# A change to a kernel

A Trainium2 kernel in raw Bass. Each change is traced through the code before it is run; then its result is given, and at the end why.

## The inputs

The reference program's inputs, by name, type and shape:

~~~text
x: float32 [16, 256, 512]
ctx_2048: float32 [16, 256, 512]
L0_attn_wq: float32 [512, 2048]
L0_attn_wk: float32 [512, 2048]
L0_attn_wv: float32 [512, 2048]
L0_attn_wo: float32 [2048, 512]
L0_xattn_gamma: float32 []
L0_ffn_router_w: float32 [512, 16]
L0_ffn_router_b: float32 [16]
L0_ffn_expert_w: float32 [512, 512]
L0_ffn_expert_b: float32 [512]
~~~

## The kernel

This version passes the check below. Parts that the changes do not touch are left out, as marked.

~~~python
import concourse.bass as bass
from concourse import mybir
from contextlib import ExitStack
import numpy as np
F32 = mybir.dt.float32
F32R = mybir.dt.float32r
BF16 = mybir.dt.bfloat16
I32 = mybir.dt.int32
ALU = mybir.AluOpType
ACT = mybir.ActivationFunctionType
AX = mybir.AxisListType
P = 128
B, L, D = 16, 256, 512
TILES = B * L // P
TB = L // P
CB = D // P
H, HD = 16, 128
HG = 4
G = H // HG
GW = HG * HD
NCH = 3 * CB + HG
KBLK = 3
XH, XD = 8, 32
XPT = P // XD
# ... lines 25 to 30 left out
CH_Q, CH_K, CH_V, CH_O = 0, CB, 2 * CB, 3 * CB
def attention_stages(nc, x, w_all, rope, xt, x1, ctx_in, ctx_t, gamma, sq, sk, mv2, mv3, x2, x2_at, cst):
    ident, identb, mask = cst["ident"], cst["identb"], cst["mask"]
    ctx = ExitStack()
    with ctx:
        def sb(name, shape, dt):
            return ctx.enter_context(nc.sbuf_tensor(name, shape, dt))
        def pb(name):
            return ctx.enter_context(nc.psum_tensor(name, [P, 512], F32))
        def sem(name):
            return ctx.enter_context(nc.semaphore(name))
        PARTS = 3
        KS = PARTS * XD
        KM = KS + 2
        AHEAD = 6
        RING = 6
        STACKS = 3
        KB = 1024
        bn1 = sb("bn1", [P, 4, 6], F32)
        mv1 = sb("mv1", [P, 4, 2], F32)
        var1 = sb("var1", [P, 4], F32)
        seed1 = sb("seed1", [P, 4], I32)
        half1 = sb("half1", [P, 4], F32)
        rstd1 = sb("rstd1", [P, 4], F32)
        nmx = sb("nmx", [P, 4, TB], F32)
        rsum = sb("rsum", [P, 4, TB], F32)
        rinv = sb("rinv", [P, 4, TB], F32)
        bn = sb("bn2", [P, 4, 6], F32)
        gam = sb("gam", [P, 1], F32)
        rstd2 = sb("rstd2", [P, TILES], F32)
        shift2 = sb("shift2", [P, TILES], F32)
        xnmx = sb("xnmx", [P, 2, XPT * CB], F32)
        xones = sb("xones", [P, XD], F32)
        bn3 = sb("bn3", [P, 6], F32)
# ... lines 65 to 74 stand in the diff
        swp = [at_x2(f"swp{i}", [P, 512], F32, 20 + 2 * i) for i in range(2)]
        qk = [[at_x2(f"{n}t{h}", [P, 2, L], F32, 40 + 8 * k + 2 * h) for h in range(HG)] for k, n in enumerate("qk")]
        pr = at_x2("pr", [P, 4, KBLK * P], F32, 56)
        prt = [at_x2("prt0", [P, KBLK * P], F32, 62)] + [at(f"prt{i}", [P, KBLK * P], F32, 1.5 * (i - 1)) for i in range(1, 4)]
        xio = at("xio", [P, 2, TB, D], F32, 4.5)
        xnt = [at("xnt0", [P, 2, CB, 2, L], F32R, 12.5), at_x2("xnt1", [P, 2, CB, 2, L], F32R, 24)]
        ohi = at("ohi", [P, HG, 512], F32R, 28.5)
        olo = at("olo", [P, HG, 512], F32R, 36.5)
        v_sb = [at(f"v{i}", [P, 4, GW], F32, 44.5 + 8 * i) for i in range(2)]
        whi = at("whi", [P, NCH + CB, 512], F32R, 60.5)
        wlo = at("wlo", [P, NCH + CB, 512], F32R, 100.5)
        osb = [at(f"xosb{i}", [P, D], F32, 4.5 + 2 * i) for i in range(2)]
        rin = at("xrin", [P, D], F32, 8.5)
        onm = at("xonm", [P, D], F32, 10.5)
        cin = at("cin", [P, 3, D], F32, 12.5)
        vt = at("vt", [P, 3, CB, P], F32, 18.5)
# ... lines 91 to 104 stand in the diff
        SC = [pb(f"sc{i}") for i in range(2)]
        TR = pb("tr")
        OB = [pb(f"ob{i}") for i in range(2)]
        s_whi, s_wlo = sem("w_hi"), sem("w_lo")
        s_trig = sem("a_trig")
        s_raw = [sem(f"a_raw{i}") for i in range(4)]
        s_const = sem("a_const")
        s_x, s_xl = [sem(f"a_xp{i}") for i in range(4)], sem("a_xl")
        s_st1, s_step1 = sem("a_st1"), sem("a_step1")
        s_nrm, s_lhi, s_llo = sem("a_nrm"), sem("a_lhi"), sem("a_llo")
        s_xs = [sem(f"a_xs{i}") for i in range(2)]
        s_xn = [sem(f"a_xn{i}") for i in range(2)]
        s_xi, s_xo = sem("a_xi"), sem("a_xo")
        s_blk = sem("a_blk")
        s_mul, s_rot = sem("a_mul"), sem("a_rot")
        s_vev = sem("a_vev")
        s_sc, s_nmx, s_exp = sem("a_sc"), sem("a_nmx"), sem("a_exp")
        s_ri, s_pr = sem("a_ri"), sem("a_pr")
        s_pt, s_pte, s_pv = sem("a_pt"), sem("a_pte"), sem("a_pv")
        s_ohi, s_olo = sem("a_ohi"), sem("a_olo")
        s_x1 = sem("a_x1")
        s_bn = sem("a_bn")
        c_shift = sem("x_shift")
        c_gam, c_step = sem("x_gam"), sem("x_step")
        c_xi = [sem(f"x_xi{i}") for i in range(6)]
# ... lines 130 to 136 stand in the diff
        c_sc, c_mx = sem("x_sc"), sem("x_mx")
        c_mt, c_mhi, c_mlo = sem("x_mt"), sem("x_mhi"), sem("x_mlo")
        c_vt = [sem(f"x_vt{i}") for i in range(3)]
        c_ts, c_exp = sem("x_ts"), sem("x_exp")
        c_pv, c_add, c_su = sem("x_pv"), sem("x_add"), sem("x_su")
        c_oe = sem("x_oe")
        c_log, c_inv, c_new = sem("x_log"), sem("x_inv"), sem("x_new")
        c_on, c_x2, c_bn = sem("x_on"), sem("x_x2"), sem("x_bn")
        block = ctx.enter_context(nc.Block())
        xv = x.rearrange("b (t p) d -> b p t d", p=P)
        PAIRS = B // 2
        UNITS = G * PAIRS
        STEPS = UNITS * 2 * HG
        SLOTS = 16
        TURNS = (4, 6, 8, 10)
        FRAME = [("V", 0, 0), ("V", 0, 1), ("V", 0, 2), ("V", 0, 3), ("Q", 0, 2), ("K", 0, 2), ("O", -1, 0), ("O", -1, 1),
                 ("Q", 0, 3), ("K", 0, 3), ("O", -1, 2), ("O", -1, 3), ("Q", 1, 0), ("K", 1, 0), ("Q", 1, 1), ("K", 1, 1)]
        FIRST, LAST = -8, SLOTS * UNITS + 12
        at, turned, number, place, order = {}, {}, {}, {}, []
        count = {"QK": 0, "V": 0, "O": 0, "L": 0}
        def enter(table, s, kind, u, i):
            table[s] = (kind, u, i)
            number[kind, u, i] = len(order)
# ... lines 160 to 163 left out
        for s in range(FIRST, LAST):
            kind, ahead, i = FRAME[s % SLOTS]
            u = s // SLOTS + ahead
            if 0 <= u < UNITS and s >= -4:
                enter(at, s, kind, u, i)
# ... lines 169 to 172 left out
        def sequence(g, kind, c):
            return NCH * g + 4 * ("QVKO" if g else "QKVO").index(kind) + c
        def weights_at(g, kind):
            return sequence(g, kind, 3) + 1
        def chunk_of(g, kind, c):
            if kind == "Q":
                return (16 if g % 2 else 0) + c
            return {"K": CH_K, "V": CH_V, "O": CH_O}[kind] + c
        def converted(s):
            f, k = s // SLOTS, s % SLOTS
            g = (f + 1) // PAIRS
            if f % PAIRS == PAIRS - 1 and 0 < g < G:
                if k < 4:
                    return [(g, "Q", k)]
                if k < 8:
                    return [(g, "V", k - 4)]
                if k in (10, 11):
                    return [(g, "K", 2 * (k - 10) + i) for i in range(2)]
            g = f // PAIRS
            if f % PAIRS == 0 and 0 <= g < G and k >= 12:
                return [(g, "O", k - 12)]
            return []
        FIRST_WEIGHTS = [(0, kind, c) for kind in "QKV" for c in range(4)]
        def last_use(g, kind):
            if kind == "Q":
                return number["K", PAIRS * (g - 1) - 1, 3] if g > 1 else 0
            u = PAIRS * g - 1
            return number[kind, u, 3] + 1 if g else 0
        cv = ctx_in.rearrange("b (t p) d -> (b t) p d", p=P)
        x1v = x1.rearrange("b p t d -> b t p d")
        X_STEPS = CB * TILES
        X_LAST = CB * (TILES + 2) + 3
        LASTU = UNITS - 1
        TAIL = SLOTS * LASTU
        last_bank = [number["O", LASTU, i] % 3 for i in range(HG)]
        XSC = [SC[0], SC[1], TR]
        XST = [PJ[last_bank[1]], PJ[last_bank[2]]]
        XSU = PJ[last_bank[3]]
        XMX, XOB = OB
# ... lines 212 to 218 stand in the diff
            return xio[:, i // 2, i % 2, :] if p == 0 else raw[:, i, :]
        @block.sync
        def _(sp):
            def load_xn(u):
                sp.wait_ge(s_xs[u % 2], 32 * (PAIRS // 2))
                for b in range(2):
                    sp.dma_start(xnt[u % 2][:, :, :, b, :].bitcast(F32), xt[2 * (u % PAIRS) + b]).then_inc(s_xn[u % 2], 16)
            def store_xn(p):
                sp.wait_ge(s_llo, 4 * p + 4)
                for b in range(2):
                    sp.dma_start(xt[2 * p + b], xnt[p % 2][:, :, :, b, :].bitcast(F32)).then_inc(s_xs[p % 2], 16)
            def load_raw(g, kind, c):
                i = sequence(g, kind, c)
                if i >= 4:
                    sp.wait_ge(s_wlo, i - 3)
                if i in (3 * CB, NCH):
                    sp.wait_ge(s_nrm, 8 if i < NCH else 4 * PAIRS)
                src = w_all[g, {"Q": CH_Q, "K": CH_K, "V": CH_V, "O": CH_O}[kind] + c]
                sp.dma_start(raw[:, i % 4, :], src).then_inc(s_raw[i % 4], 16)
            def load_plain(p):
                if p <= 2:
                    sp.wait_ge(s_wlo, 3 * CB if p == 1 else NCH)
                sp.wait_ge(s_nrm, 4 * p)
                for b in range(2):
                    sp.dma_start(raw[:, 2 * b:2 * b + 2, :], xv[2 * p + b]).then_inc(s_xl, 16)
            def load_xio(u):
                src = xv if u < PAIRS else x1
                for b in range(2):
                    sp.dma_start(xio[:, b, :, :], src[2 * (u % PAIRS) + b]).then_inc(s_xi, 16)
            def store_xio(u):
                sp.wait_ge(s_x1, 4 * u + 4)
                for b in range(2):
                    sp.dma_start(x1[2 * (u % PAIRS) + b], xio[:, b, :, :]).then_inc(s_xo, 16)
            def load_x(m):
                if m == 6:
                    sp.wait_ge(s_xo, 32 * UNITS)
                sp.dma_start(x2[:, m, :], x1v[m // 2, m % 2]).then_inc(c_xi[m % 6], 16)
            def load_context(m):
                if m >= 3:
                    sp.wait_ge(c_klo, m - 2)
                sp.dma_start(cin[:, m % 3, :], cv[m]).then_inc(c_ci[m % 3], 16)
            def load_values(m):
                if m >= 3:
                    sp.wait_ge(c_pv, CB * (m - 2))
# ... lines 263 to 283 stand in the diff
                        rows = slice(c, KS, PARTS)
                        sp.dma_start(qst[m % STACKS][rows, heads, :].bitcast(F32), qv[c // 2][:, heads, :]).then_inc(here, 16)
                        sp.dma_start(kst[m % STACKS][rows, heads, :].bitcast(F32), kv[c % 2][:, heads, :]).then_inc(here, 16)
            def max_rows(m):
                for k, (part, here) in enumerate(((mhi, c_mhi), (mlo, c_mlo))):
                    sp.wait_ge(here, m + 1)
                    row = qst[m % STACKS][KS + k:KS + k + 1, :, :].rearrange("o h (q n) -> o (h q) n", n=P)
                    sp.dma_start(row.bitcast(F32), part[:, :].bitcast(F32)).then_inc(c_row[m % STACKS], 16)
            for i in range(4):
                sp.dma_start(xio[:, i // 2, i % 2, :], xv[i // 2][:, i % 2, :]).then_inc(s_x[i], 16)
            for part in FIRST_WEIGHTS[:4]:
                load_raw(*part)
            sp.dma_start(trig[:, :, :], rope).then_inc(s_trig, 16)
            sp.dma_start(gam[:, :], gamma.rearrange("(a b) -> a b", a=1).broadcast_to([P, 1])).then_inc(c_gam, 16)
            for part in FIRST_WEIGHTS[4:]:
                load_raw(*part)
            load_plain(1)
            store_xn(0)
            for s in range(0, LAST + 1):
                u, k = s // SLOTS, s % SLOTS
                for part in converted(s):
                    load_raw(*part)
                if k == 10 and PAIRS <= u + 2 < UNITS:
                    sp.wait_ge(s_blk, number["K", u, 3] + 1)
                    load_xn(u + 2)
                if k == 12 and 0 < u <= UNITS:
                    store_xio(u - 1)
                    if u < UNITS:
                        sp.wait_ge(s_xo, 32 * u)
                        if u > UNITS - PAIRS:
                            sp.wait_ge(s_bn, 8 * (u - (UNITS - PAIRS)))
                        load_xio(u)
                if k == 13 and u + 1 < PAIRS:
# ... lines 317 to 323 stand in the diff
                        load_x(m)
                        load_context(m)
                    load_x(3)
# ... lines 327 to 344 stand in the diff
                if tile(n + 2):
                    read_stacks(n + 2)
                if tile(n + 3):
                    write_queries(n + 3)
                    write_keys(n + 3)
                if tile(n + 2):
                    load_values(n + 2)
                if tile(n + 4):
                    load_context(n + 4)
                if tile(n + 5):
                    sp.wait_ge(c_qn, n + 2)
                    load_x(n + 5)
                if tile(n + 1):
                    max_rows(n + 1)
            sp.wait_ge(s_xo, 32 * UNITS)
        @block.gpsimd
        def _(pool):
            nc.gpsimd.memset(ident[:, :], 0.0).then_inc(s_const, 1)
            pool.wait_ge(s_const, 1)
            nc.gpsimd.affine_select(out=ident[:, :], in_=ident[:, :], compare_op=ALU.not_equal, fill=1.0, base=0,
                                    pattern=[[-1, P]], channel_multiplier=1).then_inc(s_const, 1)
            def constants():
# ... lines 367 to 378 left out
            def turn_add(kind, u, h):
# ... lines 380 to 383 left out
                nc.gpsimd.tensor_tensor(qk["QK".index(kind)][h][:, :, :].rearrange("p b n -> p (b n)"), rot[r % 2][:, :],
                                        swp[r % 2][:, :], ALU.add).then_inc(s_rot, 1)
# ... lines 386 to 391 left out
            def q_rest(m):
                pool.wait_ge(c_qhi, m + 1)
                nc.gpsimd.tensor_tensor(qp[m % 2][:, 1, :], xnq[:, :], qp[m % 2][:, 0, :].bitcast(F32),
                                        ALU.subtract).then_inc(c_qlo, 1)
            def k_rest(m):
                pool.wait_ge(c_khi, m + 1)
                nc.gpsimd.tensor_tensor(kp[m % 2][:, 1, :], cin[:, m % 3, :], kp[m % 2][:, 0, :].bitcast(F32),
                                        ALU.subtract).then_inc(c_klo, 1)
            def pair_sum(n, k):
                s = CB * n + 2 * k
                a, b = xprt[s % RING], xprt[(s + 1) % RING]
                pool.wait_ge(c_pv, s + 1)
                for h in range(XPT):
                    pool.wait_ge(c_exp, 4 * (s + 1) + h + 1)
                    nc.gpsimd.tensor_tensor(a[:, h, :], a[:, h, :], b[:, h, :], ALU.add).then_inc(c_add, 1)
            def x_residual(n):
                pool.wait_ge(c_on, n + 1)
                nc.gpsimd.tensor_tensor(x2[:, n, :], onm[:, :], x2[:, n, :], ALU.add).then_inc(c_x2, 1)
            def row_of_ones(i):
                nc.gpsimd.memset(kst[i][KS:KM, :, :].bitcast(F32), 1.0).then_inc(c_ones, 1)
                pool.wait_ge(c_ones, i + 2)
            for part in FIRST_WEIGHTS[:8]:
                w_rest(*part)
            constants()
            for s in range(-3, LAST + 1):
                if s - 1 in at and at[s - 1][0] in "QK":
                    turn_add(*at[s - 1])
                if s < 1:
# ... lines 420 to 439 stand in the diff
                if tile(n + 3):
                    k_rest(n + 3)
                if tile(n):
                    pair_sum(n, 0)
                if tile(n - 2):
                    x_residual(n - 2)
                if tile(n + 4):
                    q_rest(n + 4)
        @block.tensor
        def _(pe):
            def bank_free(n):
                if n >= 3:
                    kind = order[n - 3][0]
                    done = place[order[n - 3]] + 1
                    if kind in "QK":
                        pe.wait_ge(s_mul, done)
                    elif kind == "V":
                        pe.wait_ge(s_vev, done)
                    elif kind == "L":
                        pe.wait_ge(s_llo, done)
                    else:
                        pe.wait_ge(s_x1, done)
            def projection(kind, u, i):
                n, g = number[kind, u, i], u // PAIRS
# ... lines 464 to 471 left out
                for c in range(CB):
                    w = chunk_of(g, kind, c)
                    for xpart, wpart in ((0, whi), (0, wlo), (1, whi)):
                        moving = xn[:, xpart, c, :, :].rearrange("p b n -> p (b n)")
                        if kind == "V":
# ... lines 477 to 482 left out
                last.then_inc(s_blk, 1)
            def turn(p, i):
                n, r = number["L", p, i], place["L", p, i]
# ... lines 486 to 489 left out
                last.then_inc(s_blk, 1)
            def out_projection(u, i):
                n, g = number["O", u, i], u // PAIRS
                pe.wait_ge(s_olo, HG * u + HG)
# ... lines 494 to 496 left out
                for h in range(HG):
                    for k, (o, w) in enumerate(((ohi, whi), (ohi, wlo), (olo, whi))):
                        last = nc.tensor.matmul(PJ[n % 3][:, :], o[:, h, tok], w[:, CH_O + h, :],
                                                start=(h == 0 and k == 0), stop=(h == HG - 1 and k == 2))
                last.then_inc(s_blk, 1)
            def scores(a):
                u, h, b = a // 8, a % 8 // 2, a % 2
                pe.wait_ge(s_rot, place["K", u, h] + 1)
                if a >= 2:
                    pe.wait_ge(s_exp, 2 * a - 2)
                bank, qT, kT = SC[a % 2], qk[0][h][:, b, :], qk[1][h][:, b, :]
# ... lines 508 to 519 left out
            def weigh(a):
                u, h, b = a // 8, a % 8 // 2, a % 2
                pe.wait_ge(s_pte, a + 1)
                pe.wait_ge(s_vev, place["V", u, 2 * b + 1] + 1)
# ... lines 524 to 530 left out
            def x_scores(g, q):
                m, h = g // CB, g % CB
                if h % 2 == 0 and q == 0:
                    pe.wait_ge(c_st[m % STACKS][h // 2], 16 * 2 * PARTS * (m // STACKS + 1))
# ... lines 535 to 540 left out
                nc.tensor.matmul(XSC[(4 * g + q) % 3][:, :], qst[m % STACKS][0:KS, h, q * P:(q + 1) * P],
                                 kst[m % STACKS][0:KS, h, :], start=True, stop=True).then_inc(c_sc, 1)
            def transposed_scores(s, h):
                n, c = s // CB, s % CB
                if c == 0 and h == 0:
                    pe.wait_ge(c_row[n % STACKS], 32 * (n // STACKS + 1))
                if 4 * s + h >= 2:
                    pe.wait_ge(c_exp, 4 * s + h - 1)
                else:
                    pe.wait_ge(s_x1, 4 * LASTU + 2 + h)
                nc.tensor.matmul(XST[h % 2][:, :], kst[n % STACKS][0:KM, h, c * P:(c + 1) * P],
                                 qst[n % STACKS][0:KM, h, :], start=True, stop=True).then_inc(c_ts, 1)
            def x_weigh(s):
# ... lines 554 to 558 left out
                for h in range(XPT):
# ... lines 560 to 563 left out
            def sums(n, k):
                pe.wait_ge(c_add, XPT * (2 * n + k + 1))
                if k == 0:
                    pe.wait_ge(c_on, n)
                if n == 0 and k == 0:
                    pe.wait_ge(s_x1, 4 * UNITS)
                for h in range(XPT):
# ... lines 571 to 574 left out
            def max_transposes(n):
                pe.wait_ge(c_mx, 16 * n + 16)
                pe.wait_ge(c_mlo, n)
                if n == 0:
                    pe.wait_ge(s_olo, HG * LASTU + 3)
                nc.tensor.transpose(XMX[0:XPT * CB, 0:P], xnmx[:, n % 2, :], ident[:, :]).then_inc(c_mt, 1)
            pe.wait_ge(s_const, 2)
            for s in range(FIRST, LAST):
# ... lines 583 to 590 left out
                if s in at:
                    kind, u, i = at[s]
# ... lines 593 to 598 left out
                if s == TAIL + MAX_AT:
                    max_transposes(0)
                for k in range(*SCORES_AT.get(s - TAIL, (0, 0))):
                    x_scores(k // 4, k % 4)
            pe.wait_ge(c_ones, STACKS + 1)
            for s in range(X_LAST):
                for i in range(XPT):
# ... lines 606 to 618 left out
        def _(act):
            nc.scalar.preload_act_table_set("natural_log_exp_and_others")
            act.wait_ge(c_gam, 16)
            def v_evac(u, i):
                act.wait_ge(s_blk, number["V", u, i] + 1)
                if u >= 2:
                    act.wait_ge(s_pv, 8 * (u - 1))
                nc.scalar.activation(v_sb[u % 2][:, i, :], PJ[number["V", u, i] % 3][:, :], ACT.Copy).then_inc(s_vev, 1)
# ... lines 627 to 639 left out
            def o_round(u, h):
                act.wait_ge(s_pv, 8 * u + 2 * h + 2)
                if u:
                    act.wait_ge(s_blk, number["O", u - 1, 3] + 1)
                nc.scalar.activation(ohi[:, h, :], OB[h % 2][:, :], ACT.Copy).then_inc(s_ohi, 1)
            def w_round(g, kind, c):
                i = sequence(g, kind, c)
                act.wait_ge(s_raw[i % 4], 16 * (i // 4 + 1))
                act.wait_ge(s_blk, last_use(g, kind))
                nc.scalar.activation(whi[:, chunk_of(g, kind, c), :], raw[:, i % 4, :], ACT.Copy).then_inc(s_whi, 1)
            def l_round(p, i):
                n, tok = number["L", p, i], slice(i % 2 * P, (i % 2 + 1) * P)
                act.wait_ge(s_blk, n + 1)
                if p >= 2:
                    act.wait_ge(s_xs[p % 2], 32 * (p // 2))
                nc.scalar.activation(xnt[p % 2][:, 0, :, i // 2, tok], PJ[n % 3][:, :].rearrange("p (c n) -> p c n", c=CB),
                                     ACT.Copy).then_inc(s_lhi, 1)
            def x_normed(m):
                act.wait_ge(c_shift, 1 if m < ROOTS else 2)
                act.wait_ge(c_xi[m % 6], 16 * (m // 6 + 1))
                act.wait_ge(c_qlo, m)
                nc.scalar.activation(xnq[:, :], x2[:, m, :], ACT.Identity, scale=rstd2[:, m:m + 1],
                                     bias=shift2[:, m:m + 1]).then_inc(c_qn, 1)
# ... lines 663 to 674 stand in the diff
                if h == 0 and s >= RING:
                    old = s - RING
                    act.wait_ge(c_pv, old + 1)
                    if old % 2 == 0:
                        act.wait_ge(c_su, old // 2 + 1)
                    else:
                        act.wait_ge(c_add, XPT * (old // 2 + 1))
                nc.scalar.activation(xprt[s % RING][:, h, :], XST[h % 2][:, :], ACT.Exp).then_inc(c_exp, 1)
            def output_evac(n):
                act.wait_ge(c_pv, CB * n + CB)
                if n >= 2:
                    act.wait_ge(c_on, n - 1)
                if n == 0:
                    act.wait_ge(s_xo, 32 * UNITS)
                    act.wait_ge(s_bn, 2 * TILES)
                nc.scalar.activation(osb[n % 2][:, :], XOB[:, :], ACT.Copy, scale=gam[:, 0:1]).then_inc(c_oe, 1)
            def log_of_sums(n):
                act.wait_ge(c_su, 2 * n + 2)
                act.wait_ge(c_new, 2 * n)
                nc.scalar.activation(rin[:, :], XSU[:, :], ACT.Ln).then_inc(c_log, 1)
            def inverse_of_sums(n):
                act.wait_ge(c_log, n + 1)
                nc.scalar.activation(rin[:, :], rin[:, :], ACT.Exp, scale=-1.0).then_inc(c_inv, 1)
            def max_round(n):
                act.wait_ge(c_mt, n + 1)
                if n >= 1:
                    act.wait_ge(c_row[(n - 1) % STACKS], 32 * ((n - 1) // STACKS + 1))
                nc.scalar.activation(mhi[:, :], XMX[0:XPT * CB, 0:P], ACT.Copy).then_inc(c_mhi, 1)
            X_WORK = {(0, 0): ((k_round, 3),), (0, 2): ((output_evac, -1),), (1, 1): ((x_normed, 4),), (1, 3): ((q_round, 4),),
                    (2, 2): ((max_round, 1),), (3, 0): ((log_of_sums, -1),), (3, 1): ((inverse_of_sums, -1),)}
            for s in range(FIRST, LAST + 1):
                if s - 1 in turned:
                    l_round(*turned[s - 1][1:])
                if s < -2:
                    for k in range(2 * (s - FIRST), 2 * (s - FIRST) + 2):
                        w_round(*FIRST_WEIGHTS[k])
                if s - 1 in at and at[s - 1][0] == "V":
                    v_evac(*at[s - 1][1:])
                for ahead, h in ROUND_AT.get(s % SLOTS, ()):
                    if 0 <= s // SLOTS + ahead < UNITS:
                        o_round(s // SLOTS + ahead, h)
                if s % 2 and 0 <= (s - 3) // 2 < STEPS:
                    pt_evac((s - 3) // 2)
                if s % 2 == 0 and 0 <= s // 2 < STEPS:
# ... lines 719 to 731 stand in the diff
                    max_round(0)
            for s in range(X_LAST):
                n, c = s // CB, s % CB
                for h in range(XPT):
                    if s < X_STEPS:
                        x_exps(s, h)
                    for do, d in X_WORK.get((c, h), ()):
                        if tile(n + d):
                            do(n + d)
        @block.vector
        def _(dve):
            half = HD // 2
            def rope_mul(kind, u, h):
                r, n, q = place[kind, u, h], number[kind, u, h], 2 * "QK".index(kind)
                dve.wait_ge(s_blk, n + 1)
                if r >= 2:
                    dve.wait_ge(s_rot, r - 1)
                bank = PJ[n % 3][:, :].rearrange("p (b n) -> p b n", b=2)
                ro = rot[r % 2][:, :].rearrange("p (b n) -> p b n", b=2)
                sw = swp[r % 2][:, :].rearrange("p (b n) -> p b n", b=2)
                def table(rows, k):
                    return trig[rows, k, :].unsqueeze(1).broadcast_to([rows.stop - rows.start, 2, L])
                top, low = slice(0, half), slice(half, HD)
# ... lines 755 to 757 left out
            def residual(u, i):
                if u:
                    dve.wait_ge(s_xi, 32 * u)
                n = number["O", u, i]
                dve.wait_ge(s_blk, n + 1)
                row = xio[:, i // 2, i % 2, :]
                nc.vector.tensor_tensor(row, PJ[n % 3][:, :], row, ALU.add).then_inc(s_x1, 1)
                if u >= UNITS - PAIRS:
                    k = 4 * (u - (UNITS - PAIRS)) + i
# ... lines 767 to 784 left out
            def o_rest(u, h):
                dve.wait_ge(s_ohi, HG * u + h + 1)
# ... lines 787 to 802 left out
            def plain_rstd(p):
                dve.wait_ge(s_st1, 8 * p + 8)
                step(nc.vector.tensor_scalar(var1[:, :], mv1[:, :, 1], EPS, None, ALU.add))
                step(nc.vector.tensor_scalar(seed1[:, :], var1[:, :].bitcast(I32), 1, None, ALU.logical_shift_right))
                step(nc.vector.tensor_scalar(rstd1[:, :].bitcast(I32), seed1[:, :], -1.0, float(0x5f3759df),
# ... lines 808 to 812 left out
            def normed(p, i):
                r = 4 * p + i
                if r >= 2:
                    dve.wait_ge(s_blk, number["L", (r - 2) // 4, (r - 2) % 4] + 1)
                nc.vector.tensor_scalar(xn[:, r % 2, :], plain(p, i), mv1[:, i, 0:1], rstd1[:, i:i + 1],
                                        ALU.subtract, ALU.mult).then_inc(s_nrm, 1)
            def l_rest(p, i):
                n, tok = number["L", p, i], slice(i % 2 * P, (i % 2 + 1) * P)
# ... lines 821 to 828 left out
            def roots(t):
                x_step(nc.vector.tensor_scalar(var2[:, t], mv2[:, t, 1], EPS, None, ALU.add))
                x_step(nc.vector.tensor_scalar(seed2[:, t], var2[:, t].bitcast(I32), 1, None, ALU.logical_shift_right))
                x_step(nc.vector.tensor_scalar(rstd2[:, t].bitcast(I32), seed2[:, t], -1.0, float(0x5f3759df),
                                               ALU.mult, ALU.add))
                for _ in range(4):
                    x_step(nc.vector.scalar_tensor_tensor(half2[:, t], rstd2[:, t], -0.5, rstd2[:, t], ALU.mult, ALU.mult))
                    x_step(nc.vector.tensor_tensor(half2[:, t], half2[:, t], var2[:, t], ALU.mult))
                    x_step(nc.vector.scalar_tensor_tensor(rstd2[:, t], half2[:, t], 1.5, rstd2[:, t], ALU.add, ALU.mult))
# ... lines 838 to 848 left out
            def max_rest(n):
                dve.wait_ge(c_mhi, n + 1)
                nc.vector.tensor_tensor(mlo[:, :], XMX[0:XPT * CB, 0:P], mhi[:, :].bitcast(F32),
# ... lines 852 to 877 left out
            for s in range(FIRST - 1, LAST + 1):
                if s == -3:
                    dve.wait_ge(s_trig, 16)
                if s - 1 in at:
                    kind, u, i = at[s - 1]
                    if kind in "QK":
                        rope_mul(kind, u, i)
                    elif kind == "O":
                        residual(u, i)
                for ahead, h in REST_AT.get(s % SLOTS, ()):
                    if 0 <= s // SLOTS + ahead < UNITS:
                        o_rest(s // SLOTS + ahead, h)
                if s % 2 == 0 and 0 <= s // 2 < STEPS:
                    maxima(s // 2)
                if s % 2 and 0 <= (s - 1) // 2 < STEPS:
                    normalise((s - 1) // 2)
                u, k = s // SLOTS, s % SLOTS
                if 0 <= u < PAIRS - 1 and k in (1, 2):
                    for i in (2 * k - 2, 2 * k - 1):
                        plain_stats(u + 1, i)
                    if k == 2:
                        plain_rstd(u + 1)
                if s + 1 in turned:
# ... lines 901 to 908 stand in the diff
                    maximum(k // 4, k % 4)
                if s == TAIL + MAX_AT + 1:
                    max_rest(0)
            dve.wait_ge(s_bn, 2 * TILES)
            for s in range(X_LAST):
                n, c = s // CB, s % CB
                if s == 2 * CB:
                    roots(slice(ROOTS, TILES))
                for q in range(XPT):
                    if s + AHEAD < X_STEPS:
                        maximum(s + AHEAD, q)
                    for do, d in X_WORK.get((c, q), ()):
                        if tile(n + d):
                            do(n + d)
            dve.wait_ge(c_bn, 2 * TILES)
def expert_mix(nc, router_w, router_b, expert_w, expert_b, mv3, x2, out, cst):
    ident, tri, ones = cst["ident"], cst["tri"], cst["ones"]
    ctx = ExitStack()
    with ctx:
        def sb(name, shape, dt):
            return ctx.enter_context(nc.sbuf_tensor(name, shape, dt))
        def pb(name):
            return ctx.enter_context(nc.psum_tensor(name, [P, 512], F32))
        def sem(name):
            return ctx.enter_context(nc.semaphore(name))
        BITS = 30
        GROUPS = TILES // CB
# ... lines 936 to 939 left out
        z = nc.alloc_sbuf_tensor_at("fz", [P, GROUPS, CB, 512], F32, offset=spot_of_hi)
        lo = sb("flo", [P, LORING, CB, 512], F32R)
        ew = sb("ew", [P, CB, D], F32)
        ewp = [sb(f"ewp{i}", [P, CB, D], F32R) for i in range(2)]
# ... lines 944 to 947 left out
        eb = sb("eb", [P, D], F32)
        ebp = sb("ebp", [P, D], F32R)
        pick = sb("fpick", [P, P], F32R)
        rb = sb("rb", [E, 1], F32)
        var = sb("var3", [P, TILES], F32)
        rstd = sb("rstd3", [P, TILES], F32)
        half = sb("half3", [P, TILES], F32)
        seed = sb("seed3", [P, TILES], I32)
        xn = sb("xn3", [P, 2, D], F32)
# ... lines 957 to 962 left out
        cand = sb("cand", [P, 2], I32)
        add = sb("add", [P, 1], I32)
        bits = sb("bits", [P, BITS + 1], I32)
# ... lines 966 to 968 left out
        same = sb("same", [P, P], F32)
        before = sb("before", [P, P], F32)
# ... lines 971 to 1001 left out
        def z_after(n):
            return min(EARLY, max(0, (n - 5) * EARLY // (TILES - 2)))
        @block.sync
        def _(sp):
# ... lines 1006 to 1008 left out
            sp.dma_start(eb[:, :], expert_b.rearrange("(a n) -> a n", a=1).broadcast_to([P, D])).then_inc(s_b, 16)
# ... lines 1010 to 1035 left out
        def _(pe):
# ... lines 1037 to 1079 left out
            for n in range(TILES + 3):
                if n < TILES:
# ... lines 1082 to 1097 left out
            work = [part for n in range(EARLY, TILES) for part in late(n)]
# ... lines 1099 to 1135 left out
        def _(act):
# ... lines 1137 to 1151 left out
            for n in range(TILES + 3):
                if n < TILES:
# ... lines 1154 to 1165 left out
            for n in range(EARLY, TILES):
# ... lines 1167 to 1171 left out
        def _(dve):
# ... lines 1173 to 1178 left out
            step(nc.vector.tensor_scalar(seed[:, :], var[:, :].bitcast(I32), 1, None, ALU.logical_shift_right))
            step(nc.vector.tensor_scalar(rstd[:, :].bitcast(I32), seed[:, :], -1.0, float(0x5f3759df), ALU.mult, ALU.add))
# ... lines 1181 to 1226 left out
            for n in range(TILES + 3):
                if n + 2 < TILES:
                    normed(n + 2)
                if n < TILES:
# ... lines 1231 to 1258 left out
            nc.vector.tensor_scalar(taken, pt, edge, 0.0, ALU.is_gt, ALU.add, accum_out=count[:, 2:3]).then_inc(s_pick, 1)
            nc.vector.tensor_scalar(equal, pt, edge, 0.0, ALU.is_equal, ALU.add, accum_out=count[:, 3:4]).then_inc(s_pick, 1)
            dve.wait_ge(s_tie, 2)
            nc.vector.tensor_scalar(limit[:, 0:1], CN[:, 0:1], -1.0, float(TOPK), ALU.mult, ALU.add).then_inc(s_pick, 1)
            dve.wait_ge(s_pick, 3)
            nc.vector.tensor_tensor(limit[:, 1:2], limit[:, 0:1], CN[:, 2:3], ALU.subtract).then_inc(s_pick, 1)
            dve.wait_ge(s_pick, 4)
            dve.wait_ge(s_rank, 2)
            nc.vector.scalar_tensor_tensor(equal, RK[:, :], limit[:, 1:2], equal, ALU.is_le, ALU.mult).then_inc(s_sel, 1)
            dve.wait_ge(s_sel, 1)
            nc.vector.tensor_tensor(taken, taken, equal, ALU.add).then_inc(s_sel, 1)
            dve.wait_ge(s_sel, 2)
            nc.vector.tensor_tensor(taken, taken, pt, ALU.mult).then_inc(s_sel, 1)
            dve.wait_ge(s_coef, 1)
            nc.vector.tensor_copy(coef[:, :, :].rearrange("p j i -> p i j"),
                                  LB[:, 0:TILES].rearrange("p (i j) -> p i j", i=CB)).then_inc(s_pick, 1)
            dve.wait_ge(s_pick, 5)
            dve.wait_ge(s_ze, EARLY)
            dve.wait_ge(s_zl, TILES - EARLY)
            for n in range(TILES):
                nc.vector.scalar_tensor_tensor(wide(x2[:, n, :]), zview(n), coef[:, n // CB, n % CB:n % CB + 1], wide(x2[:, n, :]),
                                               ALU.mult, ALU.add).then_inc(s_out, 1)
# ... lines 1281 to 1288 stand in the diff
            return ctx.enter_context(nc.sbuf_tensor(name, shape, dt))
        cst = dict(ident=sb("ident", [P, P], F32), identb=sb("identb", [P, P], BF16), mask=sb("mask", [P, P], BF16),
                   ones=sb("ones", [P, P], BF16), tri=sb("tri", [P, P], BF16))
        mv2 = sb("mv2", [P, TILES, 2], F32)
        mv3 = sb("mv3", [P, TILES, 2], F32)
        x2_at = -(-nc.sbuf_base // 32) * 32
        x2 = sb("x2", [P, TILES, D], F32)
        attention_stages(nc, x, w_all, rope, xt, x1, ctx_in, ctx_t, gamma, sq, sk, mv2, mv3, x2, x2_at, cst)
        expert_mix(nc, router_w, router_b, expert_w, expert_b, mv3, x2, out, cst)
def rope_table():
    inv = (1.0 / np.power(np.float32(10000.0), np.arange(0, HD, 2, dtype=np.float32) / np.float32(HD))).astype(np.float32)
    ang = (np.arange(L, dtype=np.float32)[:, None] * inv[None, :]).astype(np.float64).T
    cos, sin = np.cos(ang), np.sin(ang)
    turn, swap = np.concatenate([cos, cos]), np.concatenate([sin, -sin])
    return np.ascontiguousarray(np.stack([SCALE * turn, SCALE * swap, turn, swap], 1).astype(np.float32))
def kernel(**inputs):
    import numpy as _np
    import concourse.bacc as _bacc
    from concourse import mybir as _mybir
    from concourse.bass_utils import run_bass_kernel_spmd as _run
    nc = _bacc.Bacc("TRN2", target_bir_lowering=False, num_devices=1)
    wq, wk, wv, wo = (_np.asarray(inputs[f"L0_attn_w{k}"]) for k in "qkvo")
    proj = [w.reshape(CB, P, G, GW).transpose(2, 0, 1, 3) for w in (wq, wk, wv)]
    w_all = _np.ascontiguousarray(_np.concatenate(proj + [wo.reshape(G, HG, P, D)], axis=1))
    ctx_t = _np.asarray(inputs["ctx_2048"]).reshape(TILES, P, CB, P).transpose(0, 3, 2, 1)
# ... lines 1314 to 1320 left out
    for name, a in feeds.items():
        a = _np.ascontiguousarray(a)
        arrays[f"in_{name}_dram"] = a
        args[name] = nc.dram_tensor(f"in_{name}_dram", a.shape, _mybir.dt.from_np(a.dtype), kind="ExternalInput").ap()
    out = nc.dram_tensor("out_0_dram", (B, L, D), _mybir.dt.float32, kind="ExternalOutput").ap()
# ... lines 1326 to 1328 left out
~~~

## The check

Each version is built for the chip and then run in the instruction-level simulator with its race detector on. The run must end, and the outputs must be finite and agree with the reference within bounds. A version can fail by a data race, a semaphore race, a deadlock, NaN or inf, wrong values, a read of memory that it has not written, or a refusal by the build. The simulator fills memory that was never written with NaN and refuses most reads of bytes that still belong to an earlier tile.

## Change 1, to the kernel above

~~~diff
--- before.py
+++ after.py
@@ -65,10 +65,13 @@
         area = -(-nc.sbuf_base // 32) * 32
         sb("area", [P, 141 * KB // 4 - 128], F32)
         def at_x2(name, shape, dt, kb):
-            return nc.alloc_sbuf_tensor_at(name, shape, dt, offset=x2_at + kb * KB)
+            return nc.alloc_sbuf_tensor_at(name, shape, dt, offset=x2_at + int(kb * KB))
         def at(name, shape, dt, kb):
             return nc.alloc_sbuf_tensor_at(name, shape, dt, offset=area + int(kb * KB))
         raw = at_x2("raw4", [P, 4, 512], F32, 0)
+        var2 = at_x2("var2", [P, TILES], F32, 63.5)
+        seed2 = at_x2("seed2", [P, TILES], I32, 63.625)
+        half2 = at_x2("half2", [P, TILES], F32, 63.75)
         xn = at_x2("xn1", [P, 2, D], F32, 8)
         trig = at_x2("trig", [P, 4, L], F32, 12)
         rot = [at_x2(f"rot{i}", [P, 512], F32, 16 + 2 * i) for i in range(2)]
@@ -91,14 +94,11 @@
         xnq = at("xn2", [P, D], F32, 24.5)
         mhi = at("xmhi", [XPT * CB, P], F32R, 26.5)
         mlo = at("xmlo", [XPT * CB, P], F32R, 27)
-        var2 = at("var2", [P, TILES], F32, 27.5)
-        seed2 = at("seed2", [P, TILES], I32, 27.75)
-        half2 = at("half2", [P, TILES], F32, 28)
-        STACK_AT = (0, CH_V, CH_K)
+        STACK_AT = (CH_V, NCH, CH_K)
         qst = [at(f"qst{i}", [P, XPT, D], F32R, 60.5 + 2 * STACK_AT[i]) for i in range(STACKS)]
         kst = [at(f"kst{i}", [P, XPT, D], F32R, 100.5 + 2 * STACK_AT[i]) for i in range(STACKS)]
-        qp = [at(f"qp{i}", [P, 2, D], F32R, 60.5 + 2 * NCH + 4 * i) for i in range(2)]
-        kp = [at(f"kp{i}", [P, 2, D], F32R, 100.5 + 2 * NCH + 4 * i) for i in range(2)]
+        qp = [at(f"qp{i}", [P, 2, D], F32R, 60.5 + 4 * i) for i in range(2)]
+        kp = [at(f"kp{i}", [P, 2, D], F32R, 100.5 + 4 * i) for i in range(2)]
         RING_AT = (60.5 + 2 * CH_O, 100.5 + 2 * CH_O, 28.5, 36.5, 44.5, 52.5)
         xprt = [at(f"xprt{i}", [P, XPT, D], F32, RING_AT[i]) for i in range(RING)]
         PJ = [pb(f"pj{i}") for i in range(3)]
@@ -130,7 +130,7 @@
         c_ci = [sem(f"x_ci{i}") for i in range(3)]
         c_qn, c_qhi, c_qlo = sem("x_qn"), sem("x_qhi"), sem("x_qlo")
         c_khi, c_klo = sem("x_khi"), sem("x_klo")
-        c_qw, c_kw = sem("x_qw"), sem("x_kw")
+        c_qw, c_kw = ([sem(f"x_{n}w{i}") for i in range(2)] for n in "qk")
         c_st = [[sem(f"x_st{i}{k}") for k in range(2)] for i in range(STACKS)]
         c_row = [sem(f"x_row{i}") for i in range(STACKS)]
         c_ones = sem("x_ones")
@@ -212,7 +212,7 @@
         SCORES_AT = {15: (0, 1), 16: (1, 2), 18: (2, 4), 19: (4, 6), 20: (6, 9), 21: (9, 12), 22: (12, 14), 23: (14, 16),
                      24: (16, 19), 25: (19, 22), 26: (22, 23), 27: (23, 24)}
         MAX_AT = 24
-        ROOTS = TILES - 8
+        ROOTS = TILES // 2
         def tile(n):
             return 0 <= n < TILES
         def plain(p, i):
@@ -263,21 +263,19 @@
                 sp.dma_start(vt[:, m % 3, :, :], ctx_t[m]).then_inc(c_vt[m % 3], 16)
             def write_queries(m):
                 sp.wait_ge(c_qlo, m + 1)
-                sp.dma_start(sq[m % 2].rearrange("h p d -> p h d"), qp[m % 2][:, :, :].bitcast(F32)).then_inc(c_qw, 16)
+                sp.dma_start(sq[m % 3].rearrange("h p d -> p h d"), qp[m % 2][:, :, :].bitcast(F32)).then_inc(c_qw[m % 2], 16)
             def write_keys(m):
                 sp.wait_ge(c_klo, m + 1)
-                sp.dma_start(sk[m % 2].rearrange("h p d -> p h d"), kp[m % 2][:, :, :].bitcast(F32)).then_inc(c_kw, 16)
+                sp.dma_start(sk[m % 3].rearrange("h p d -> p h d"), kp[m % 2][:, :, :].bitcast(F32)).then_inc(c_kw[m % 2], 16)
             def read_stacks(m):
-                sp.wait_ge(c_qw, 16 * m + 16)
-                sp.wait_ge(c_kw, 16 * m + 16)
-                if m == 1:
-                    sp.wait_ge(s_blk, number["V", LASTU, 3] + 1)
-                if m == 2:
-                    sp.wait_ge(s_blk, number["K", LASTU, 3] + 1)
+                sp.wait_ge(c_qw[m % 2], 16 * (m // 2) + 16)
+                sp.wait_ge(c_kw[m % 2], 16 * (m // 2) + 16)
+                if m < STACKS:
+                    sp.wait_ge(s_blk, number["VQK"[m], LASTU, 3] + 1)
                 if m >= STACKS:
                     sp.wait_ge(c_ts, 16 * (m - STACKS) + 16)
-                qv = sq[m % 2].rearrange("h (j r) d -> h r j d", j=XPT)
-                kv = sk[m % 2].rearrange("h (j r) d -> h r j d", j=XPT)
+                qv = sq[m % 3].rearrange("h (j r) d -> h r j d", j=XPT)
+                kv = sk[m % 3].rearrange("h (j r) d -> h r j d", j=XPT)
                 for k in range(2):
                     heads, here = slice(2 * k, 2 * k + 2), c_st[m % STACKS][k]
                     for c in range(PARTS):
@@ -317,7 +315,7 @@
                     store_xn(u + 1)
                 if k == 15 and u + 2 < PAIRS:
                     load_plain(u + 2)
-                if s == TAIL + 1:
+                if s == TAIL - 6:
                     sp.wait_ge(s_wlo, NCH * G)
                     sp.wait_ge(s_blk, number["K", LASTU - 1, 3] + 1)
                     for m in range(3):
@@ -327,18 +325,20 @@
                     load_x(4)
                     load_values(0)
                     load_values(1)
-                if s == TAIL + 11:
+                if s == TAIL:
                     write_queries(0)
                     write_keys(0)
-                if s == TAIL + 13:
-                    read_stacks(0)
+                if s == TAIL + 3:
                     write_queries(1)
                     write_keys(1)
                     load_context(3)
-                    read_stacks(1)
-                if s == TAIL + 16:
+                if s == TAIL + 5:
+                    read_stacks(0)
+                if s == TAIL + 6:
                     write_queries(2)
                     write_keys(2)
+                if s == TAIL + 10:
+                    read_stacks(1)
                 if s == TAIL + MAX_AT + 3:
                     max_rows(0)
             for n in range(TILES):
@@ -420,20 +420,20 @@
                     w_rest(*FIRST_WEIGHTS[11 + s])
                 for part in converted(s):
                     w_rest(*part)
-                if s == TAIL + 7:
+                if s in (TAIL - 1, TAIL + 2, TAIL + 5):
+                    q_rest((s - TAIL + 1) // 3)
+                    k_rest((s - TAIL + 1) // 3)
+                if s == TAIL + 8:
+                    q_rest(3)
                     nc.gpsimd.memset(xones[:, :], 1.0).then_inc(c_ones, 1)
                     pool.wait_ge(c_ones, 1)
                     pool.wait_ge(s_blk, number["V", LASTU, 3] + 1)
                     row_of_ones(0)
+                if s == TAIL + 11:
+                    pool.wait_ge(s_rot, 2 * HG * UNITS)
+                    pool.wait_ge(s_blk, number["K", LASTU, 3] + 1)
                     row_of_ones(1)
-                if s in (TAIL + 10, TAIL + 12, TAIL + 14):
-                    q_rest((s - TAIL - 10) // 2)
-                    k_rest((s - TAIL - 10) // 2)
-                if s == TAIL + 15:
-                    pool.wait_ge(s_blk, number["K", LASTU, 3] + 1)
-                    pool.wait_ge(c_klo, 3)
                     row_of_ones(2)
-            q_rest(3)
             for n in range(TILES + 2):
                 if tile(n - 1):
                     pair_sum(n - 1, 1)
@@ -663,12 +663,12 @@
             def q_round(m):
                 act.wait_ge(c_qn, m + 1)
                 if m >= 2:
-                    act.wait_ge(c_qw, 16 * (m - 1))
+                    act.wait_ge(c_qw[m % 2], 16 * (m // 2))
                 nc.scalar.activation(qp[m % 2][:, 0, :], xnq[:, :], ACT.Copy).then_inc(c_qhi, 1)
             def k_round(m):
                 act.wait_ge(c_ci[m % 3], 16 * (m // 3 + 1))
                 if m >= 2:
-                    act.wait_ge(c_kw, 16 * (m - 1))
+                    act.wait_ge(c_kw[m % 2], 16 * (m // 2))
                 nc.scalar.activation(kp[m % 2][:, 0, :], cin[:, m % 3, :], ACT.Copy).then_inc(c_khi, 1)
             def x_exps(s, h):
                 act.wait_ge(c_ts, 4 * s + h + 1)
@@ -719,13 +719,13 @@
                     exps(s // 2)
                 for part in converted(s):
                     w_round(*part)
-                if s in (TAIL + 9, TAIL + 11, TAIL + 13):
-                    if s == TAIL + 9:
-                        act.wait_ge(s_blk, number["Q", LASTU, 3] + 1)
-                    x_normed((s - TAIL - 9) // 2)
-                    q_round((s - TAIL - 9) // 2)
-                    k_round((s - TAIL - 9) // 2)
-                if s == TAIL + 20:
+                if s in (TAIL - 2, TAIL + 1, TAIL + 4):
+                    if s == TAIL - 2:
+                        act.wait_ge(s_blk, number["K", LASTU - 1, 3] + 1)
+                    x_normed((s - TAIL + 2) // 3)
+                    q_round((s - TAIL + 2) // 3)
+                    k_round((s - TAIL + 2) // 3)
+                if s == TAIL + 7:
                     x_normed(3)
                     q_round(3)
                 if s == TAIL + MAX_AT:
@@ -901,8 +901,7 @@
                     normed(*turned[s + 1][1:])
                 if s - 1 in turned:
                     l_rest(*turned[s - 1][1:])
-                if s == TAIL + 6:
-                    dve.wait_ge(s_blk, number["K", LASTU - 1, 3] + 1)
+                if s == TAIL - 30:
                     dve.wait_ge(s_bn, 2 * ROOTS)
                     roots(slice(0, ROOTS))
                 for k in range(*SCORES_AT.get(s - TAIL, (0, 0))):
@@ -1281,8 +1280,8 @@
 def decoder_layer(nc, x, ctx_in, ctx_t, w_all, gamma, router_w, router_b, expert_w, expert_b, rope, out):
     xt = nc.dram_tensor("xt_scratch", [B, P, 2, CB, L], F32).ap()
     x1 = nc.dram_tensor("x1_scratch", [B, P, TB, D], F32).ap()
-    sq = nc.dram_tensor("sq_scratch", [2, 2, P, D], F32).ap()
-    sk = nc.dram_tensor("sk_scratch", [2, 2, P, D], F32).ap()
+    sq = nc.dram_tensor("sq_scratch", [3, 2, P, D], F32).ap()
+    sk = nc.dram_tensor("sk_scratch", [3, 2, P, D], F32).ap()
     ctx = ExitStack()
     with ctx:
         def sb(name, shape, dt):
~~~

### Trace

**1. Diff inventory.** Derived sizes: TILES 32, PAIRS 8, UNITS 32, LASTU 31, TAIL 496, LAST 524, NCH 16.
- `at_x2` takes fractional kb. `var2`, `seed2`, `half2` move from area 27.5 to x2 63.5, 63.625, 63.75.
- `STACK_AT` becomes (8, 16, 4). `qp`, `kp` move to weight chunks 0..3.
- `c_qw`, `c_kw` become two semaphores each.
- `ROOTS` goes from 24 to 16.
- Scratch `sq`, `sk` goes from two to three slots. `read_stacks` gets new waits.
- Sync: tail loads move to 490, writes to 496, 499, 502, reads to 501, 506.
- Pool: rests at 495, 498, 501; `q_rest(3)` and row 0 at 504; rows 1, 2 at 507.
- Act: rounds at 494, 497, 500; tile 3's query at 503.
- DVE: first `roots` at 466, without its `s_blk` wait.

**2. Space of the small root tensors.** Each is 32*4 = 128 bytes. `pr` is 4*384*4 = 6 KiB at 56..62, and `prt0` is 1.5 KiB at 62..63.5. The three occupy 63.5..63.875 inside the 64 KiB of x2, touching no printed neighbour. They do overlap `x2[:, 31, :]` at 62..64. Can `load_x(31)` land before the second `roots`? It is issued at n=26 after `sp.wait_ge(c_qn, n + 2)`, that is 28. `x_normed(27)` has then passed `c_shift` 2, so the second roots call is finished.

**3. Space of stacks and pieces.** A chunk is 2 KiB. `qst` is 4*512*4 = 8 KiB, four chunks: qst0 76.5..84.5 (V), qst1 92.5..100.5 (chunks 16..19), qst2 68.5..76.5 (K). kst1 is 132.5..140.5, and the area ends at 141 KiB - 512 bytes = 140.5, an exact fit. `qp` covers 60.5..68.5, `kp` 100.5..108.5. The O chunks at 84.5..92.5 remain `xprt0`.

**4. Are chunks 0..3 free at 494?** `chunk_of` gives Q of odd g chunks 16+c, so group 3 (units 24..31) uses 16..19. Chunks 0..3 last served group 2, ending at unit 23. Act waits for `number["K", LASTU - 1, 3] + 1` before its first write, far beyond that. Pool and sync follow act through `c_qhi`, `c_khi`, `c_qlo` and `c_klo`.

**5. Loads at 490.** K(30,3) sits in slot 480+9 = 489. `cin` (12.5..18.5), `vt` (18.5..24.5) and `xnq` (24.5..26.5) overlay xnt0 (12.5..28.5), which serves even units; unit 30 ends with K(30,3). The wait is kept. x2 tiles 0..4 overlay `raw` and `xn1`; `s_wlo` 64 ends raw's use. Is x1 final in DRAM? Tiles 0..4 come from units 24 and 25, and at slot 476 sync waited `s_xo` 32*29. Tile 5 comes later; tile 6 waits for all stores.

**6. Roots at 466.** `residual(27, 3)` is O in slot 459, handled by DVE at 460. The final total `2 * TILES` implies two increments a tile, so 16 tiles give `s_bn` 32 before 466; unit 28's first residual comes at 471. The removed `s_blk` wait protected bytes in xnt0, which no longer hold these tensors. DVE's `mlo` at 27 is in xnt0 too: `max_rest` waits `c_mhi`, from act after act's own `s_blk` wait. `x_normed` switches to `c_shift` 2 at m=16; that runs at n=12, while the second roots runs at s=8 (n=2). Rows 16.. of rstd2 are disjoint columns from those read meanwhile. The inner lines ending `roots` are left out.

**7. Piece semaphores.** `q_round(2)` waits c_qw[0] >= 16*(2//2) = 16, write 0. `q_round(3)` waits c_qw[1] >= 16, write 1. A middle m=17 waits 128 on [1]; writes 1,3,...,15 are eight, giving 128. Last m=31 waits 240, fifteen writes. `read_stacks(31)` waits 256, sixteen. Can two DMAs be in flight on one semaphore? Write m+2 needs `c_qlo`, behind `q_round(m + 2)`, which waited for write m. They are serial; the key side has the same chain.

**8. DRAM slot reuse.** `write_queries(3)` overwrites sq[0]. `c_qlo` 4 is now reached at pool slot 504 and says nothing of `read_stacks(0)` having landed, so is there a race? Sync first passes `max_rows(0)` at 523, waiting `c_mhi` 1. That needs `c_mt`, `c_mx` 16 and hence tile 0's scores, for which PE waited on c_st[0][0] and [1] at 96 each, the full total. Reads are complete. For n>=1, `read_stacks(n + 2)` waits c_ts >= 16n. PE runs scores about six steps ahead, so it has consumed both c_st of tile n before finishing tile n-1's transposed scores; the exact loop lines are left out, but AHEAD = 6 and DVE's matching loop show the distance. DMA completion is taken from full counts, as the Trainium skill's "DMA: Bandwidth & Descriptors" requires.

**9. Stack destinations.** `"VQK"[m]` matches the V, Q, K placement. V(31,3) is slot 499, Q(31,3) 504, K(31,3) 505. Reads are issued at 501, 506 and in n=0. From m=3 `c_ts` covers the last readers, as transposed scores follow plain scores on PE. DMA rows are 0..95, ones rows 96..97, so they are disjoint.

**10. Rows of ones.** Row 0 waits V(31,3). Rows 1 and 2 wait K(31,3), which also covers Q. `c_ones` goes 1, 2, 3, 4, and PE waits 4. The new `s_rot` wait needs 2*4*32 = 256: the last `turn_add`, K(31,3), is at pool slot 506, before 507. One printed increment per call makes 256. The removed `c_klo` 3 wait guarded nothing in the new placement.

**11. Cycles.** Act 494 needs sync 490, which needs PE 489. Pool 495 needs act 494; sync 496 needs pool 495; act 497 needs `c_qlo` 1 from pool 495. Pool 498, sync 499, act 500 (c_qw[0], sync 496), pool 501, sync 501 and 502 follow. Act 503 needs c_qlo 3 (501) and c_qw[1] (499). Pool 504 needs act 503. Sync 492 needs unit 29's residual (DVE 492) and its stores. Every edge listed here goes back in slots, or stays in one slot toward an engine that does not wait on its source there; `exps` precede the new rounds in act's step.

**12. Context and queries after the tail.** `load_context(3)` at 499 waits `c_klo` 1, so cin[0] is free. `k_round(3)` at n=0 waits c_ci[0] 32 and c_kw[1] 16. `q_rest(3)` happens once, in its new place, and the loop continues with tile 4. `x_normed(3)` waits `c_qlo` 3 before overwriting `xnq`.

**13. Legality.** Operand shapes and engines are unchanged; offsets are multiples of 128 bytes. Two semaphores are added, keeping the printed set near ninety, below the 256 on the core, of which some are reserved.

**14. Weighing.** No step leaves a fault. The riskiest new access is the overwrite of sq[0] by tile 3 after the early `q_rest(3)`, closed by `max_rows(0)` with `sp.wait_ge(here, m + 1)` ahead of it. The version is expected to pass; the residual risk lies in left-out lines of `roots` and the PE loop.

Verdict before the run: it passes the check (chance of passing: 85 in 100).

### Result

The version passed the check. It also gave the right result on a Trainium2 chip.

## Why change 1 passed

A near version failed with a data race:

~~~text
RaceCondition: Serialization hazard (Pool instruction with Q7 core 6 writing SBUF partitions 96-111 then Pool instruction with Q7 core 0 writing SBUF partitions 96-111): the earlier instruction is Pool instruction #343 and engine Pool is only synchronized with Pool instructions through #341 when the current instruction issues; two Q7 cores both reading, or both writing, the same 16 SBUF partitions at the same time can corrupt data and hang the Pool engine (seen on trn2 hardware). Make the Pool engine wait for the earlier instruction's completion before it issues the current one.
Earlier instruction:
[cut]
~~~

From that version to this one:

~~~diff
--- before.py
+++ after.py
@@ -431,4 +431,5 @@
                     row_of_ones(0)
                 if s == TAIL + 11:
+                    pool.wait_ge(s_rot, 2 * HG * UNITS)
                     pool.wait_ge(s_blk, number["K", LASTU, 3] + 1)
                     row_of_ones(1)
~~~

The place most easily broken is `row_of_ones(1)`, moved to `TAIL + 11`. It memsets `kst[i][KS:KM, :, :]`, partitions 96 and 97. In a Pool compute instruction the Q7 cores are counted from the operand's start partition, so core 0 writes here.

At `TAIL + 10` Pool issues `turn_add` for the last key block, a `tensor_tensor` that writes all 128 partitions of `qk`, where core 6 writes 96 to 111. The rule comes from the message: two Q7 cores both writing the same 16 partitions need a completion wait between them, whatever the addresses. The Trainium skill's "GPSIMD Engine Reference" adds that consecutive Pool instructions are no barrier between cores.

`pool.wait_ge(s_rot, 2 * HG * UNITS)` waits for 2*4*32 = 256, the increment of that last `turn_add`. The next line waits on `s_blk`, which only shows that PE finished.

The near version lacks exactly this `s_rot` line, and its message shows Pool synchronised through #341 while #343 is pending. The pair is likely the last `turn_add` (#343) and the `row_of_ones(1)` memset.

Row 0 is safe: the wait on `c_ones` 1 after the full-height `xones` memset covers `q_rest(3)` and everything before it. Row 2 follows row 1's own wait.

The trace in hindsight. The outcome was right, but the deciding reason is missing. Step 10 counted `s_rot` to 256 and placed the last `turn_add` at slot 506, yet never said that this wait keeps core 6 and core 0 apart on partitions 96 to 111. Step 14 therefore named another access as riskiest.

Step 13 is false in "Operand shapes and engines are unchanged": the two `roots` calls go from 24 and 8 columns to 16 and 16.

Step 8 rested on left-out PE lines for later tiles, though `max_rows(n)`, issued in the pass before, waits `c_mhi` n+1 and so closes each one. Step 6 left the end of `roots` unprinted. The pass settles both doubts for the simulator, and the chip run gave the right result.

To carry over. When a Pool instruction that starts at a nonzero partition is moved, list the Pool instructions just before it and require a wait on Pool's own completion, or an explicit drain, wherever different Q7 cores, counted from each start partition, write the same 16 partitions; here the `s_blk` wait on PE does not give it.
